# A change to a kernel

A Trainium2 kernel in Tile for eight cores. Each change is traced through the code before it is run; then its result is given, and at the end why.

## The inputs

From the reference program:

~~~python
kernel_name = 'mk_conv_seq_d1_conv_nchw256_8f67ee'
_drawn_inputs = setup_float32
def setup_float32(seed: int = 0):
    np.random.seed(seed)
    _w = jnp.asarray
    def _rec_inputs():
        import jax
        import jax.numpy as jnp
        _gk = jax.random.key(0)
        x = 7.22e-05 + 1 * jax.random.normal(jax.random.fold_in(_gk, 1), (32, 256, 32, 32), jnp.float32)
        return x
    x = _rec_inputs()
    def _L0_conv_setup():
        import jax, jax.numpy as jnp
        import numpy as np
        GROUPS = 8
        EPS = 1e-05
        def _group_norm(x, w, b):
            B, C, H, W = x.shape
            xr = x.reshape(B, GROUPS, C // GROUPS, H, W)
            mean = xr.mean(axis=(2, 3, 4), keepdims=True)
            var = xr.var(axis=(2, 3, 4), keepdims=True)
            h = (xr - mean) * jax.lax.rsqrt(var + EPS)
            h = h.reshape(B, C, H, W)
            return h * w[None, :, None, None] + b[None, :, None, None]
        key = jax.random.key(0)
        ks = jax.random.split(key, 4)
        B, C, H, W = (32, 256, 32, 32)
        x = jax.random.normal(ks[0], (B, C, H, W), dtype=jnp.float32)
        norm_w = jnp.ones((C,), dtype=jnp.float32)
        norm_b = jnp.zeros((C,), dtype=jnp.float32)
        qkv_w = jax.random.normal(ks[1], (3 * C, C), dtype=jnp.float32) * (1.0 / np.sqrt(C))
        qkv_b = jnp.zeros((3 * C,), dtype=jnp.float32)
        proj_w = jax.random.normal(ks[2], (C, C), dtype=jnp.float32) * (1.0 / np.sqrt(C))
        proj_b = jnp.zeros((C,), dtype=jnp.float32)
        return {'x': x, 'norm_w': norm_w, 'norm_b': norm_b, 'qkv_w': qkv_w, 'qkv_b': qkv_b, 'proj_w': proj_w, 'proj_b': proj_b}
    _L0_conv_all = _L0_conv_setup()
    _L0_conv_in = {k: v for k, v in _L0_conv_all.items() if k in ('norm_w', 'norm_b', 'qkv_w', 'qkv_b', 'proj_w', 'proj_b', )}
    del _L0_conv_all
    return {
        "x": x,
        "L0_conv_norm_w": _L0_conv_in["norm_w"],
        "L0_conv_norm_b": _L0_conv_in["norm_b"],
        "L0_conv_qkv_w": _L0_conv_in["qkv_w"],
        "L0_conv_qkv_b": _L0_conv_in["qkv_b"],
        "L0_conv_proj_w": _L0_conv_in["proj_w"],
        "L0_conv_proj_b": _L0_conv_in["proj_b"],
    }
def setup_float32(seed=0):
    import zlib
    import numpy as np
    out = dict(_drawn_inputs(seed))
    spreads = {'L0_conv_norm_w': (1.0, 0.2),
     'L0_conv_norm_b': (0.0, 0.1),
     'L0_conv_qkv_b': (0.0, 0.1),
     'L0_conv_proj_b': (0.0, 0.1)}
    factors = {}
    for name, (base, spread) in spreads.items():
        noise = np.random.default_rng([zlib.crc32(name.encode()), seed]).standard_normal(out[name].shape)
        drawn = base * np.exp(spread * noise) if base else spread * noise
        out[name] = jnp.asarray(drawn.astype(out[name].dtype))
    for name, factor in factors.items():
        out[name] = (out[name] * factor).astype(out[name].dtype)
    return out
def setup_inputs():
    return {k: jnp.asarray(v).astype(jnp.bfloat16) for k, v in setup_float32(0).items()}
~~~

## The kernel

This version passes the check below.

~~~python
import itertools
from concourse import mybir
from concourse import bass
from concourse.libnrt import PhysicalAddress, get_dma_mask_from_physical, logical_to_physical_core_id
from concourse.masks import make_identity
BF = mybir.dt.bfloat16
F32 = mybir.dt.float32
ALU = mybir.AluOpType
ACTF = mybir.ActivationFunctionType
ENG = mybir.EngineType
NB = 4
BLOCKS = [(b, q, 512) for b in range(NB - 1) for q in (0, 512)][:-1]
BLOCKS += [(NB - 2, q, 256) for q in (512, 768)]
BLOCKS += [(NB - 1, q, 256) for q in range(0, 1024, 256)]
NCH = len(BLOCKS)
WHOLE = 4
OWN_SEM = NCH - 2
CHUNKS = [c for n in range(NCH) for c in ([(n, (0, 1))] if n < WHOLE else [(n, (0,)), (n, (1,))])]
LN_SAFE = 40.0
def input_shard_spec():
    return {}
def target_of(arm):
    rank = arm.logical % 8
    pa = PhysicalAddress.from_phys(
        logical_to_physical_core_id(arm.logical - rank, arm.node_id_4), node_id=arm.node_id_4
    )
    return rank, pa
def kernel(tc, ins, outs):
    nc = tc.nc
    x = ins["x"].rearrange("b c h w -> b c (h w)")
    out = outs[0].rearrange("b c h w -> b c (h w)")
    with (
        tc.sbuf_pool(name="big", bufs=1) as big,
        tc.sbuf_pool(name="work", bufs=2) as work,
        tc.psum_pool(name="ps", bufs=2) as ps,
        tc.manual_schedule(engines={ENG.PE, ENG.Activation, ENG.DVE, ENG.Pool, ENG.SP}),
    ):
        land = [big.tile([128, 7, 2, nq] if n < WHOLE else [128, 2, 7, nq], BF, name=f"land{n}") for n, (_, _, nq) in enumerate(BLOCKS[:-1])]
        nq = BLOCKS[-1][2]
        tail0 = big.tile([128, 7, nq], BF, name="tail0")
        tail1 = big.tile([128, 7, nq + NCH], BF, name="tail1")
        final = big.tile([128, 2 * nq + NCH], BF, name="final")
        flags = tail1[:, :, nq:]
        mine = final[:, 2 * nq:]
        xt = [big.tile([128, 2, 1024], BF, name=f"xt{b}") for b in range(NB)]
        wqkv = big.tile([128, 6, 256], BF, name="wqkv")
        wp = big.tile([128, 2, 256], BF, name="wp")
        vrow = big.tile([14, 128], BF, name="vrow")
        nc.scalar.preload_act_table_set("natural_log_exp_and_others")
        for arm in tc.SwitchCoreId([ENG.SP, ENG.Activation], n=128):
            src = x[arm.logical % 8 * NB].rearrange("(h p) n -> p h n", p=128)
            nc.sync.dma_start(out=xt[0][:, 0:1], in_=src[:, 0:1])
            for i in range(2):
                nc.scalar.dma_start(out=xt[0][:, 1:2, i * 512:(i + 1) * 512], in_=src[:, 1:2, i * 512:(i + 1) * 512])
        def load_vec(eng, r0, name):
            src = ins[name].rearrange("(t p) -> t p", p=128)
            eng.dma_start(out=vrow[r0:r0 + src.shape[0], :], in_=src)
        w_src = ins["L0_conv_qkv_w"].rearrange("(t p) c -> p t c", p=128)
        load_vec(nc.sync, 0, "L0_conv_norm_w")
        nc.sync.dma_start(out=wqkv[:, 0:4], in_=w_src[:, 0:4])
        nc.sync.dma_start(out=wqkv[:, 4:6], in_=w_src[:, 4:6])
        nc.sync.dma_start(out=wp[:], in_=ins["L0_conv_proj_w"].rearrange("(t p) c -> p t c", p=128))
        warm = big.tile([128, 512], BF, name="warm")
        nc.vector.memset(warm[:], 0.0)
        ident = big.tile([128, 128], BF, name="ident")
        make_identity(nc, ident[:])
        load_vec(nc.gpsimd, 2, "L0_conv_norm_b")
        load_vec(nc.gpsimd, 4, "L0_conv_qkv_b")
        load_vec(nc.gpsimd, 10, "L0_conv_proj_b")
        G = big.tile([128, 128], F32, name="G")
        nc.vector.memset(G[:], 0.0)
        for g in range(4):
            nc.vector.memset(G[32 * g:32 * g + 32, 32 * g:32 * g + 32], 1.0 / 32)
        ones = big.tile([128, 128], BF, name="ones")
        nc.gpsimd.memset(ones[:], 1.0)
        spare = work.tile([128, 8, 512], BF, name="P", tag="P")
        junk = spare[:, 0:2, :].rearrange("p a n -> p (a n)")
        nc.gpsimd.memset(flags, 0.0)
        def mm_tile(dt=F32, n=512):
            return ps.tile([128, n], dt, name="mm", tag="mm", bufs=4)
        def sp_tile(dt=F32, n=2 * 512):
            return ps.tile([128, n], dt, name="sp", tag="sp", bufs=2)
        wps = sp_tile(F32, 512)
        def warm_up(k):
            for _ in range(2 * k):
                nc.tensor.matmul(wps[:, 0:256], lhsT=warm[:, 0:128], rhs=warm[:, 0:256], start=True, stop=True)
        warm_up(9)
        M32 = big.tile([128, 2, 256], F32, name="M32")
        Mbf = big.tile([128, 2, 256], BF, name="Mbf")
        W32 = big.tile([128, 2, 256], F32, name="W32")
        Wbf = big.tile([128, 2, 256], BF, name="Wbf")
        wpT = big.tile([128, 2, 256], BF, name="wpT")
        vec = big.tile([128, 12], F32, name="vec")
        vecb = big.tile([128, 12], BF, name="vecb")
        cst = big.tile([128, 4], F32, name="cst")
        vt = [big.tile([128, 8, 256], BF, name=f"vt{i}") for i in range(2)]
        state = [dict() for _ in range(NB)]
        late = []
        def flush():
            todo = sorted(late, key=lambda t: t[0])
            late.clear()
            for _, f in todo:
                f()
        def stats_dve(b, h):
            s = state[b]
            if "mv" not in s:
                s["mv"] = work.tile([128, 2, 2], F32, name="mv", tag="mv")
            st = work.tile([128, 2, 6], F32, name="st", tag="st")
            for i in range(2):
                nc.vector.bn_stats(st[:, i, :], xt[b][:, h, i * 512:(i + 1) * 512])
            nc.vector.bn_aggr(s["mv"][:, :, h], st[:].rearrange("p a s -> p (a s)"))
            mean, square = s["mv"][:, 0, h:h + 1], s["mv"][:, 1, h:h + 1]
            nc.vector.scalar_tensor_tensor(square, mean, mean, square, op0=ALU.mult, op1=ALU.add)
        def stats_act(b, h):
            s = state[b]
            if "mv" not in s:
                s["mv"] = work.tile([128, 2, 2], F32, name="mv", tag="mv")
            nc.scalar.activation(junk, xt[b][:, h, :], ACTF.Identity, scale=1.0 / 1024,
                                 accum_out=s["mv"][:, 0, h:h + 1])
            nc.scalar.activation(junk, xt[b][:, h, :], ACTF.Square, scale=1.0 / 32,
                                 accum_out=s["mv"][:, 1, h:h + 1])
        def group(b, first=None, meanwhile=None):
            s = state[b]
            gps = mm_tile(F32, 4)
            nc.tensor.matmul(gps[:], lhsT=G[:], rhs=s["mv"][:].rearrange("p s h -> p (s h)"), start=True, stop=True)
            v2 = work.tile([128, 2], F32, name="v2", tag="v2")
            r = work.tile([128, 2], F32, name="r", tag="r")
            a = work.tile([128, 2], F32, name="a", tag="a")
            gm = work.tile([128, 2], F32, name="gm", tag="gm")
            mb = work.tile([128, 2], BF, name="mb", tag="mb")
            if first:
                first()
            nc.vector.tensor_copy(gm[:], gps[:, 0:2])
            nc.vector.tensor_mul(v2[:], gm[:], gm[:])
            nc.vector.scalar_tensor_tensor(v2[:], gps[:, 2:4], 1e-5, v2[:], op0=ALU.add, op1=ALU.subtract)
            nc.scalar.activation(v2[:], v2[:], ACTF.Ln)
            nc.scalar.activation(r[:], v2[:], ACTF.Exp, scale=-0.5)
            nc.gpsimd.tensor_copy(mb[:], gm[:])
            if meanwhile:
                meanwhile()
            nc.gpsimd.tensor_tensor(a[:], r[:], vec[:, 0:2], op=ALU.mult)
            s.update(r=r, a=a, mb=mb)
        def scale_one(b, key, src, urgent=False):
            s = state[b]
            s[key] = dst = work.tile([128, 2, 256], BF, name=key, tag=key)
            for h in range(2):
                if urgent:
                    nc.vector.tensor_scalar(dst[:, h, :], src[:, h, :], s["r"][:, h:h + 1], vec[:, h:h + 1],
                                            op0=ALU.mult, op1=ALU.mult)
                else:
                    eng = nc.vector if key == "Mb" else nc.gpsimd
                    eng.tensor_scalar_mul(dst[:, h, :], src[:, h, :], s["a"][:, h:h + 1])
        def offset(b, key, w, k):
            s = state[b]
            ups = mm_tile(F32, 2)
            for h in range(2):
                for c in range(2):
                    nc.tensor.matmul(ups[:, h:h + 1], lhsT=s[w][:, c, h * 128:(h + 1) * 128],
                                     rhs=s["mb"][:, c:c + 1], start=(c == 0), stop=(c == 1))
            s[key] = u = work.tile([128, 2], F32, name=key, tag=key, bufs=3)
            nc.vector.tensor_sub(u[:], cst[:, 2 * k:2 * k + 2], ups[:])
            if k == 0:
                nc.vector.tensor_mul(u[:], u[:], s["a"][:])
        def proj_t(b, q, h):
            s = state[b]
            if "t" not in s:
                s["t"] = work.tile([128, 2, 1024], BF, name="t", tag="t")
            p = mm_tile()
            for c in range(2):
                nc.tensor.matmul(p[:], lhsT=s["Mb"][:, c, h * 128:(h + 1) * 128],
                                 rhs=xt[b][:, c, q * 512:(q + 1) * 512], start=(c == 0), stop=(c == 1))
            return p
        def evac_t(b, q, h, p):
            s = state[b]
            dst = s["t"][:, h, q * 512:(q + 1) * 512]
            if h:
                nc.vector.tensor_scalar(dst, p[:], s["a"][:, h:h + 1], s["ut"][:, h:h + 1],
                                        op0=ALU.mult, op1=ALU.add)
            else:
                nc.scalar.activation(dst, p[:], ACTF.Identity, scale=s["a"][:, h:h + 1], bias=s["ut"][:, h:h + 1])
        def proj_v(b, j):
            s = state[b]
            p = mm_tile()
            for jj in range(2):
                for c in range(2):
                    nc.tensor.matmul(p[:, jj * 256:(jj + 1) * 256],
                                     lhsT=xt[b][:, c, (2 * j + jj) * 128:(2 * j + jj + 1) * 128],
                                     rhs=s["Wb"][:, c, :], start=(c == 0), stop=(c == 1))
            dst = vt[b % 2][:, 2 * j:2 * j + 2, :]
            copy = nc.vector.tensor_copy if j % 2 else nc.scalar.copy
            late.append((0, lambda: copy(dst, p[:].rearrange("p (j n) -> p j n", j=2))))
        blk = [dict() for _ in range(NCH)]
        def scores(n):
            b, q0, nq = BLOCKS[n]
            s = state[b]
            P = work.tile([128, 8, nq], BF, name="P", tag="P")
            A = work.tile([128, 2, nq], BF, name="A", tag="A")
            D = work.tile([128, nq], BF, name="D", tag="D")
            blk[n].update(P=P, D=D)
            def add(k):
                if k == 1:
                    nc.vector.tensor_add(A[:], P[:, 0:2, :], P[:, 2:4, :])
                else:
                    nc.vector.tensor_add(A[:], A[:], P[:, 2 * k:2 * k + 2, :])
                if k == (1 if n == NCH - 1 else 3):
                    nc.vector.tensor_add(D[:], A[:, 0, :], A[:, 1, :])
            g = 1024 // nq
            for k in range(8 // g):
                sp = sp_tile()
                for jj in range(g):
                    j = g * k + jj
                    for c in range(2):
                        nc.tensor.matmul(sp[:, jj * nq:(jj + 1) * nq], lhsT=xt[b][:, c, j * 128:(j + 1) * 128],
                                         rhs=s["t"][:, c, q0:q0 + nq], start=(c == 0), stop=(c == 1))
                flush()
                nc.scalar.activation(P[:, g * k:g * k + g, :], sp[:].rearrange("p (j n) -> p j n", j=g),
                                     ACTF.Exp, scale=1.0 / 16)
                for m in range(g * k // 2, g * (k + 1) // 2):
                    if m and (n < NCH - 1 or m == 1):
                        late.append((1, lambda m=m: add(m)))
                yield
        def attend(n, cc):
            b, q0, nq = BLOCKS[n]
            P, D = blk[n]["P"], blk[n]["D"]
            last = n == NCH - 1
            if last:
                og = [final[:, 0:nq], final[:, nq:2 * nq]]
            else:
                og = work.tile([128, 2, nq], BF, name="og" if n < OWN_SEM else f"og{n}", tag="og" if n < OWN_SEM else f"og{n}",
                               bufs=3 if n < OWN_SEM else 1)
                blk[n]["og"] = og
                og = [og[:, 0, :], og[:, 1, :]]
            rz = work.tile([128, 512], F32, name="rz", tag="rz")
            def invert(zb):
                ln = work.tile([128, 512], F32, name="ln", tag="ln")
                nc.scalar.activation(ln[:, 0:nq], zb[:, 0:nq], ACTF.Ln)
                nc.scalar.activation(rz[:, 0:nq], ln[:, 0:nq], ACTF.Exp, scale=-1.0)
                late.append((3, lambda: nc.vector.tensor_reduce(
                    mine[:, n:n + 1], ln[:, 0:nq], axis=mybir.AxisListType.X, op=ALU.max, apply_absolute_value=True)))
            if last:
                xu = big.tile([128, 2, nq], F32, name="xu")
                for h in range(2):
                    nc.gpsimd.tensor_scalar(xu[:, h, :], xt[b][:, h, q0:q0 + nq], state[b]["uo"][:, h:h + 1], None, op0=ALU.add)
            def finish(h, p):
                o = work.tile([128, 512], F32, name="o", tag="o")
                if last:
                    cuts = [slice(q, q + nq // 2) for q in (0, nq // 2)]
                    for c in cuts:
                        nc.vector.tensor_mul(o[:, c], p[:, c], rz[:, c])
                    for c in cuts:
                        nc.vector.tensor_tensor(og[h][:, c], o[:, c], xu[:, h, c], op=ALU.add)
                    ship(n, (h,), cc)
                    return
                nc.vector.tensor_mul(o[:, 0:nq], p[:, 0:nq], rz[:, 0:nq])
                nc.vector.scalar_tensor_tensor(og[h], o[:, 0:nq], state[b]["uo"][:, h:h + 1],
                                               xt[b][:, h, q0:q0 + nq], op0=ALU.add, op1=ALU.add)
                hs = next(hs for m, hs in CHUNKS if m == n and h in hs)
                if h == hs[-1]:
                    ship(n, hs, cc)
            def row_sums():
                zb = mm_tile()
                parts = [D[:], *(P[:, j, :] for j in range(4, 8))] if last else [D[:]]
                for i, part in enumerate(parts):
                    nc.tensor.matmul(zb[:, 0:nq], lhsT=ones[:], rhs=part, start=(i == 0), stop=(i == len(parts) - 1))
                late.append((0, lambda: invert(zb)))
            av = []
            for h in range(2):
                p = mm_tile()
                av.append(p)
                for jq in range(2):
                    for j in range(4 * jq, 4 * jq + 4):
                        nc.tensor.matmul(p[:, 0:nq], lhsT=vt[b % 2][:, j, h * 128:(h + 1) * 128], rhs=P[:, j, :],
                                         start=(j == 0), stop=(j == 7))
                        if last and (h, j) == (0, 1):
                            row_sums()
                    if h == 0 and jq == 1:
                        if not last:
                            row_sums()
                        late.append((2, lambda p=p: finish(0, p)))
                    elif h == jq == 1:
                        late.append((2, lambda p=p: finish(1, p)))
                    yield
        owed = []
        def ship(n, hs, cc):
            b, q0, nq = BLOCKS[n]
            k = CHUNKS.index((n, hs))
            h0, h1 = hs[0], hs[-1] + 1
            last = n == NCH - 1
            if last:
                src, dst = ((final[:, 0:nq], tail0[:]), (final[:, nq:], tail1[:]))[h0]
                own, lands = final[:, 0:2 * nq].rearrange("p (h n) -> p h n", h=2), [dst[:, :, 0:nq]]
            else:
                og = blk[n]["og"]
                src, dst = (og[:], land[n][:]) if n < WHOLE else (og[:, h0, :], land[n][:, h0])
                own = og[:]
                lands = [land[n][:, :, h] if n < WHOLE else land[n][:, h] for h in hs]
            if h1 == 2:
                nc.sync.dma_start(out=out[b, :, q0:q0 + nq].rearrange("(h p) n -> p h n", p=128), in_=own)
            out_r = out.rearrange("(r b) (h p) n -> b h p r n", b=NB, p=128)
            def store(eng, r0, r1):
                for h, t in zip(hs, lands):
                    eng.dma_start(out=out_r[b, h, :, r0:r1, q0:q0 + nq], in_=t[:, r0 - 1:r1 - 1])
            split, end = n >= NCH - 2, (n, hs) == CHUNKS[-1]
            parts = [(1, 4, cc.sems[k]), (4, 8, cc.sems[k + 4])] if split else [(1, 8, cc.sems[k])]
            def expect(arm, r0, r1, sem):
                tot = 0
                for r in range(r0, r1):
                    peer = logical_to_physical_core_id(arm.logical + r, arm.node_id_4)
                    tot += get_dma_mask_from_physical(peer, arm.pa.phys).bit_count()
                cc.wait_inc(sem, tot, acquire=[dst[:, r0 - 1:r1 - 1]])
            if split and (last or h0):
                owed.append((nc.scalar, expect, store, *parts[0]))
            if last or not split:
                owed.append((nc.sync, expect, store, *parts[-1]))
            if last and not end:
                engines = [ENG.Pool]
            else:
                engines = [ENG.Pool, ENG.SP, ENG.Activation] if end else [ENG.Pool, ENG.SP]
            for arm in tc.SwitchCoreId(engines, n=128):
                rank, pa = target_of(arm)
                if rank:
                    mask = get_dma_mask_from_physical(arm.pa.phys, pa.phys)
                    done = cc.sems[len(CHUNKS) + 4 + (mask.bit_count() == 16)] if n >= OWN_SEM else None
                    sem = next(sem for r0, r1, sem in parts if r0 <= rank < r1)
                    cc.remote_dma(dst[:, rank - 1], src, remote_sem=sem, pid=pa.pnc, routing_id=pa.rid,
                                  dma_engine_mask=mask, local_sem=done)
                    if done is not None:
                        cc.wait_inc(done, mask.bit_count(), acquire_for_writing=[src], block_collective=end)
                else:
                    if n == 0:
                        cc.wait_entry_barrier(synchronizes=[*(t[:] for t in land), tail0[:], tail1[:]])
                    if split and not last:
                        for part in parts[h0:]:
                            expect(arm, *part)
                            store(nc.sync, *part[:2])
                    elif end or not last:
                        for eng, wait, put, r0, r1, sem in owed:
                            wait(arm, r0, r1, sem)
                            put(eng, r0, r1)
            if end or not split:
                owed.clear()
        def run(*streams):
            todo = [[0, k, g] for k, g in streams]
            first = todo[0]
            while todo:
                st = min(todo, key=lambda t: (t[0] + (0.1 if t is first else 0.5)) / t[1])
                st[0] += 1
                if next(st[2], "end") == "end" or st[0] == st[1]:
                    for _ in st[2]:
                        pass
                    todo.remove(st)
        with tc.collective(replica_groups=[list(range(8))], shared_outs=[*(t[:] for t in land), tail0[:], tail1[:]], sems=len(CHUNKS) + 6) as cc:
            stats_act(0, 0)
            stats_dve(0, 1)
            for b in range(1, NB):
                nc.vector.memset(xt[b][:, 0:2, 0:1], 0.0)
            for arm in tc.SwitchCoreId([ENG.SP], n=128):
                for b in range(1, NB):
                    nc.sync.dma_start(out=xt[b][:], in_=x[arm.logical % 8 * NB + b].rearrange("(h p) n -> p h n", p=128))
            mps = [mm_tile(F32, 256), sp_tile(F32, 256)]
            def product(h, o):
                nc.tensor.matmul(mps[h][:], lhsT=wqkv[:, o, h * 128:(h + 1) * 128], rhs=wqkv[:, 2 + o, :],
                                 start=(o == 0), stop=(o == 1))
            product(1, 0)
            product(1, 1)
            vps = mm_tile(BF, 16)
            nc.tensor.transpose(vps[:, 0:12], vrow[0:12, :], ident[0:12, 0:12])
            nc.vector.tensor_copy(vec[:], vps[:, 0:12])
            nc.scalar.activation(W32[:, 1, :], mps[1][:], ACTF.Copy, scale=vec[:, 1:2])
            def other_half():
                product(0, 0)
                product(0, 1)
                nc.scalar.copy(M32[:, 0, :], mps[0][:])
            def cast():
                nc.gpsimd.tensor_copy(vecb[:], vec[:])
                nc.vector.tensor_copy(Mbf[:, 1, :], mps[1][:])
                nc.gpsimd.tensor_copy(Mbf[:, 0, :], M32[:, 0, :])
            group(0, other_half, cast)
            warm_up(1)
            tps = mm_tile(BF)
            for o in range(2):
                for t in range(2):
                    nc.tensor.transpose(tps[:, o * 256 + t * 128:o * 256 + (t + 1) * 128],
                                        wp[:, t, o * 128:(o + 1) * 128], ident[:])
            warm_up(2)
            cps = mm_tile(F32, 2)
            for h in range(2):
                hs = slice(h * 128, (h + 1) * 128)
                for o in range(2):
                    nc.tensor.matmul(cps[:, h:h + 1], lhsT=wqkv[:, 2 + o, hs], rhs=vecb[:, 4 + o:5 + o],
                                     start=(o == 0), stop=False)
                for c in range(2):
                    nc.tensor.matmul(cps[:, h:h + 1], lhsT=Mbf[:, c, hs], rhs=vecb[:, 2 + c:3 + c],
                                     start=False, stop=(c == 1))
            warm_up(1)
            s = state[0]
            s["Mb"] = work.tile([128, 2, 256], BF, name="Mb", tag="Mb")
            nc.vector.tensor_scalar(s["Mb"][:, 0, :], M32[:, 0, :], s["r"][:, 0:1], vec[:, 0:1], op0=ALU.mult, op1=ALU.mult)
            nc.scalar.activation(s["Mb"][:, 1, :], W32[:, 1, :], ACTF.Copy, scale=s["r"][:, 1:2])
            nc.vector.tensor_copy(cst[:, 0:2], cps[:])
            nc.vector.tensor_copy(wpT[:], tps[:].rearrange("p (h n) -> p h n", h=2))
            offset(0, "ut", "Mb", 0)
            p00 = proj_t(0, 0, 0)
            p01 = proj_t(0, 0, 1)
            evac_t(0, 0, 0, p00)
            nc.scalar.copy(M32[:, 1, :], mps[1][:])
            evac_t(0, 0, 1, p01)
            gw = mm_tile()
            for h in range(2):
                for o in range(2):
                    nc.tensor.matmul(gw[:, h * 256:(h + 1) * 256], lhsT=wqkv[:, 4 + o, h * 128:(h + 1) * 128],
                                     rhs=wpT[:, o, :], start=(o == 0), stop=(o == 1))
            p10 = proj_t(0, 1, 0)
            p11 = proj_t(0, 1, 1)
            nc.vector.tensor_copy(W32[:], gw[:].rearrange("p (h n) -> p h n", h=2))
            evac_t(0, 1, 0, p10)
            scale_one(0, "Wb", W32, True)
            evac_t(0, 1, 1, p11)
            nc.gpsimd.tensor_copy(Wbf[:], W32[:])
            def const_v():
                cps = mm_tile(F32, 2)
                for h in range(2):
                    hs = slice(h * 128, (h + 1) * 128)
                    for o in range(2):
                        nc.tensor.matmul(cps[:, h:h + 1], lhsT=wpT[:, o, hs], rhs=vecb[:, 8 + o:9 + o],
                                         start=(o == 0), stop=False)
                    for c in range(2):
                        nc.tensor.matmul(cps[:, h:h + 1], lhsT=Wbf[:, c, hs], rhs=vecb[:, 2 + c:3 + c],
                                         start=False, stop=(c == 1))
                nc.vector.tensor_add(cst[:, 2:4], cps[:], vec[:, 10:12])
                offset(0, "uo", "Wb", 1)
                yield
            def stats(b):
                for h in range(2):
                    stats_dve(b, h)
                    yield
            def pause():
                yield
            def scales(b):
                group(b)
                yield
                scale_one(b, "Mb", M32)
                scale_one(b, "Wb", W32)
                yield
            def make_t(b):
                for q in range(2):
                    for h in range(2):
                        if q + h == 0:
                            p = proj_t(b, 0, 0)
                            offset(b, "ut", "Mb", 0)
                        else:
                            p = proj_t(b, q, h)
                        late.append((0, lambda q=q, h=h, p=p: evac_t(b, q, h, p)))
                        yield
            def make_v(b):
                for j in range(4):
                    proj_v(b, j)
                    if b and j == 1:
                        offset(b, "uo", "Wb", 1)
                    yield
            def s_len(n):
                return 8 * BLOCKS[n][2] // 1024
            for n in range(NCH):
                b, q0, nq = BLOCKS[n]
                if n == 2:
                    flush()
                streams = [(s_len(n), scores(n))]
                if n:
                    streams.append((4, attend(n - 1, cc)))
                if n == 0:
                    streams.append((5, itertools.chain(make_v(0), const_v())))
                    streams.append((3, itertools.chain(pause(), stats(1))))
                elif n == 1:
                    streams.append((7, itertools.chain(pause(), scales(1), make_t(1))))
                elif q0 == 0:
                    streams.append((4, make_v(b)))
                    if b + 1 < NB:
                        streams.append((4, itertools.chain(stats(b + 1), scales(b + 1))))
                elif q0 >= 512 and b + 1 < NB:
                    if q0 == 512:
                        ts = make_t(b + 1)
                    streams.append((nq // 128, itertools.islice(ts, nq // 128)))
                run(*streams)
            for _ in attend(NCH - 1, cc):
                flush()
            top = big.tile([128, 2], F32, name="top")
            safe = big.tile([128, 1], mybir.dt.int32, name="safe")
            nc.vector.tensor_reduce(top[:, 0:1], flags, axis=mybir.AxisListType.XY, op=ALU.max)
            nc.vector.tensor_reduce(top[:, 1:2], mine, axis=mybir.AxisListType.X, op=ALU.max)
            nc.vector.tensor_scalar(safe[:], top[:, 0:1], top[:, 1:2], LN_SAFE, op0=ALU.max, op1=ALU.is_le)
        def redo(b):
            xf = xt[0]
            nc.sync.dma_start(out=xf[:], in_=x[bass.ds(b, 1)].rearrange("o (h p) n -> p (o h) n", p=128))
            k = 0
            s = state[0] = dict()
            for h in range(2):
                stats_dve(k, h)
            group(k)
            scale_one(k, "Mb", M32)
            scale_one(k, "Wb", W32)
            offset(k, "ut", "Mb", 0)
            offset(k, "uo", "Wb", 1)
            for q in range(2):
                for h in range(2):
                    evac_t(k, q, h, proj_t(k, q, h))
            for j in range(4):
                proj_v(k, j)
                flush()
            with tc.For_i(0, 1024, 128) as q0:
                qs = bass.ds(q0, 128)
                sp = sp_tile()
                for g in range(2):
                    for c in range(2):
                        nc.tensor.matmul(sp[:, g * 512:(g + 1) * 512], lhsT=s["t"][:, c, qs],
                                         rhs=xf[:, c, g * 512:(g + 1) * 512], start=(c == 0), stop=(c == 1))
                m = work.tile([128, 1], F32, name="m", tag="m")
                z = work.tile([128, 1], F32, name="z", tag="z")
                nc.vector.tensor_reduce(m[:], sp[:], axis=mybir.AxisListType.X, op=ALU.max)
                nc.vector.tensor_scalar_mul(m[:], m[:], -1.0 / 16)
                both = work.tile([128, 8, 512], BF, name="P", tag="P")
                P = both[:, 0:2, :].rearrange("p a n -> p (a n)")
                PT = both[:, 2:4, :].rearrange("p a n -> p (a n)")
                nc.scalar.activation(P, sp[:], ACTF.Exp, scale=1.0 / 16, bias=m[:], accum_out=z[:])
                nc.vector.reciprocal(z[:], z[:])
                nc.vector.tensor_scalar_mul(P, P, z[:])
                pp = sp_tile(BF, 1024)
                for j in range(8):
                    nc.tensor.transpose(pp[:, j * 128:(j + 1) * 128], P[:, j * 128:(j + 1) * 128], ident[:])
                nc.scalar.copy(PT, pp[:])
                og = work.tile([128, 2, 128], BF, name="og", tag="og", bufs=3)
                for h in range(2):
                    av = mm_tile()
                    for j in range(8):
                        nc.tensor.matmul(av[:, 0:128], lhsT=vt[k % 2][:, j, h * 128:(h + 1) * 128],
                                         rhs=PT[:, j * 128:(j + 1) * 128], start=(j == 0), stop=(j == 7))
                    nc.vector.scalar_tensor_tensor(og[:, h, :], av[:, 0:128], s["uo"][:, h:h + 1], xf[:, h, qs],
                                                   op0=ALU.add, op1=ALU.add)
                nc.sync.dma_start(out=out[bass.ds(b, 1), :, qs].rearrange("o (h p) n -> p (o h) n", p=128), in_=og[:])
        ok = nc.values_load(safe[0:1, 0:1], min_val=0, max_val=1)
        with tc.If(ok == 0, preferred_fallthrough_block=False):
            with tc.For_i(0, NB * 8, 1) as b:
                redo(b)
~~~

## The check

Each version is built for the chip and then run in the instruction-level simulator with its race detector on. The run must end, and the outputs must be finite and agree with the reference within bounds. A version can fail by a data race, a semaphore race, a deadlock, NaN or inf, wrong values, a read of memory that it has not written, or a refusal by the build. The simulator fills memory that was never written with NaN and refuses most reads of bytes that still belong to an earlier tile. Tile gives a tile its slot at its first write; tiles of one tag take their slots in the order in which the code first writes them, while other ready work may be reordered; a deadlock over slots is found when the kernel is built.

## Change 1, to the kernel above

~~~diff
--- before.py
+++ after.py
@@ -235,7 +235,7 @@
                 ln = work.tile([128, 512], F32, name="ln", tag="ln")
                 nc.scalar.activation(ln[:, 0:nq], zb[:, 0:nq], ACTF.Ln)
                 nc.scalar.activation(rz[:, 0:nq], ln[:, 0:nq], ACTF.Exp, scale=-1.0)
-                late.append((3, lambda: nc.vector.tensor_reduce(
+                late.append((1 if last else 3, lambda: nc.vector.tensor_reduce(
                     mine[:, n:n + 1], ln[:, 0:nq], axis=mybir.AxisListType.X, op=ALU.max, apply_absolute_value=True)))
             if last:
                 xu = big.tile([128, 2, nq], F32, name="xu")
@@ -245,8 +245,9 @@
                 o = work.tile([128, 512], F32, name="o", tag="o")
                 if last:
                     cuts = [slice(q, q + nq // 2) for q in (0, nq // 2)]
-                    for c in cuts:
-                        nc.vector.tensor_mul(o[:, c], p[:, c], rz[:, c])
+                    parts = p if h else [p[:, c] for c in cuts]
+                    for c, part in zip(cuts, parts):
+                        nc.vector.tensor_mul(o[:, c], part, rz[:, c])
                     for c in cuts:
                         nc.vector.tensor_tensor(og[h][:, c], o[:, c], xu[:, h, c], op=ALU.add)
                     ship(n, (h,), cc)
@@ -263,10 +264,19 @@
                 for i, part in enumerate(parts):
                     nc.tensor.matmul(zb[:, 0:nq], lhsT=ones[:], rhs=part, start=(i == 0), stop=(i == len(parts) - 1))
                 late.append((0, lambda: invert(zb)))
-            av = []
             for h in range(2):
+                if last and h:
+                    half = nq // 2
+                    ends = [mm_tile(F32, half) for _ in range(2)]
+                    for i, p in enumerate(ends):
+                        for j in range(8):
+                            nc.tensor.matmul(p[:], lhsT=vt[b % 2][:, j, 128:256], rhs=P[:, j, i * half:(i + 1) * half],
+                                             start=(j == 0), stop=(j == 7))
+                        if i:
+                            late.append((2, lambda: finish(1, [p[:] for p in ends])))
+                        yield
+                    return
                 p = mm_tile()
-                av.append(p)
                 for jq in range(2):
                     for j in range(4 * jq, 4 * jq + 4):
                         nc.tensor.matmul(p[:, 0:nq], lhsT=vt[b % 2][:, j, h * 128:(h + 1) * 128], rhs=P[:, j, :],
@@ -465,7 +475,13 @@
                 if n == 2:
                     flush()
                 streams = [(s_len(n), scores(n))]
-                if n:
+                if n and nq < 512:
+                    before = attend(n - 1, cc)
+                    for _ in range(2):
+                        next(before)
+                        flush()
+                    streams.append((2, before))
+                elif n:
                     streams.append((4, attend(n - 1, cc)))
                 if n == 0:
                     streams.append((5, itertools.chain(make_v(0), const_v())))
~~~

### Trace

1. The hunks in order.
 - `invert`: the late priority of the `mine` reduce becomes 1 for the last block (n=10), else stays 3.
 - `finish`: for the last block the products come from `parts`, which is column slices of one PSUM tile for h=0 and a list of two APs for h=1.
 - `attend`: the list `av` goes. For `last and h`, two `mm` tiles of [128,128] F32 replace one of width 256, filled by 8 matmuls each, with one late `finish`, then `return`.
 - Main loop: for nq<512 (n=5..10), two steps of `attend(n-1)`, each followed by `flush()`, run before `scores(n)`. The rest runs as a stream of weight 2.

2. Reduce priority. BLOCKS has five blocks of 512, indices 5 and 6 at b=2 and 7..10 at b=3, so NCH=11. In the tail loop, flush 1 runs `invert`, which appends the reduce to a cleared `late`. Flush 2 holds reduce (1) and `finish(0)` (2). The reduce writes `mine[:, 10:11]`, inside `final[:, 2*nq:]`. Does it collide with the send of `final[:, 0:nq]`? The columns are disjoint, 0..255 against 522. The send that carries `mine` is `final[:, nq:]`, issued by `finish(1)` in flush 4, after the reduce. Column 9 comes from `attend(9)`: its invert is in the second pre-flush at n=10, and its reduce in the first flush of `scores(10)`. All eleven columns precede the last send. Closed.

3. `finish` with h=0: `[p[:, c] for c in cuts]` gives columns 0:128 and 128:256, as before. With h=1, the list holds two APs of 128 columns against `o[:, c]` and `rz[:, c]`, also 128 wide. Each product has one PSUM input and one SBUF input, which the Trainium skill allows VectorE. The shapes agree.

4. The two end tiles. `rhs=P[:, j, i*half:(i+1)*half]` with half=128 reads 0:128, then 128:256 of a [128,8,256] tile. `lhsT=vt[1][:, j, 128:256]` is the h=1 slice the old code formed. Each tile has start at j=0 and stop at j=7. Could the second group's start clear the first's partial sum? The tiles hold separate slots of tag `mm`, and PSUM tiles are padded to a bank, so each start clears only its own bank.

5. Closures: `lambda: finish(1, [p[:] for p in ends])` binds `p` inside the comprehension, and `ends` is not reassigned. The h=0 lambda has `p=p`, so reuse of the name `p` does not reach it. The generator yields at h0/jq0, h0/jq1, i=0 and i=1, four times. The tail loop flushes after each, so `finish(1)` is issued on the fourth before `return`. `av` has no other use in `attend`; `redo` has its own.

6. `mm` slots at the tail: four. Tiles in first-write order are p0(9), zb(9), p1(9), p0(10), zb(10), end0, end1. The p1(9) reader is appended during run(10) and issued in tail flush 1. The p0(10) reader is in flush 2 and zb(10)'s in flush 1. At end0 and end1 all older tiles have readers already issued. Live at most: end0 and end1 plus p0(10), whose product may still run. No cycle.

7. Loop change, reads of `D`. At n=5, is D(4) written before `row_sums` reads it? `late` holds `add(3)` of block 4, which writes D. The first `next(before)` issues only p0 with j=0..3. The following `flush()` runs `add(3)`, and the second `next` issues `row_sums`. So D's write precedes its read. For 256-wide blocks the last scores step appends m=2 and m=3, flushed at the same place. For block 10, D comes from `add(1)`, flushed in step k=1 of `scores(10)`, before the tail's `row_sums` at (0,1). D is covered.

8. Reads of `vt`, whose copies are also late. n=5: in run(4) keys put scores' fourth step at 3.1/4 and the others' at 3.5/4, so only the j=3 copy (rows 6,7) is unissued. The first `next` reads rows 0..3 only; the flush writes rows 6,7; the second reads 4..7. n=8: run(7) goes scores at .05, attend and make_v at .25/.125, make_v at .375, scores at .55, then make_v at .625 and .875. Copies j=2 and j=3 (rows 4..7) are pending. The first `next` of `attend(7)` reads rows 0..3, copied by j=0 and j=1 and flushed at .55. The flush then issues rows 4..7 before they are read. This was the tightest place, and it holds by the split at jq.

9. `mm` pressure in front of the pre-steps. At n=8 p1(6), v2 and v3 are pending with readers in `late`; p0(7) is the fourth tile. The flush issues a copy of v2 on ScalarE, and of v3 and `finish(1)` on VectorE, all depending on earlier PE work. At n=5 pending are p1(3) and v3, then p0(4). At n=6 pending are p1(4) and one projection, then p0(5). Within run(7): v0, p1(6), v1 and the `offset` tile make four, p0(6) and zb(6) having had readers issued in the pre-flushes. The immediate `tensor_sub` in `offset` thus finds its PE input able to get a slot. No deadlock.

10. Work tags. P(n) takes the slot of P(n-2), whose readers in `attend(n-2)` were issued by run(n-1): the stream of 2 drains the rest of `before` at st[0]==2. `rz`, `ln` and `o` have two slots. The first pre-flush runs `finish(1)` of n-2 with rz(n-2); the second writes rz(n-1). The reduce on ln(n-2) was flushed earlier. `uo` of b=2 comes from run(4) and of b=3 from run(7), before the first `finish` that reads it. `t` of b=3: q=0 parts are flushed by n=6, and q=1 parts by the first pre-flush at n=7.

11. Semaphores and collectives. Ship order stays (n-2, second half), (n-1, first half) and so on; `CHUNKS.index`, `parts`, `owed` and `done` are untouched. For n>=9 each local increment is waited for on Pool before the next send, as printed. Stores on SP still follow their `expect`. The input loads were issued before any of these waits.

12. Weighing: no fault found. The riskiest new access is the early read of `vt[1]` by `attend(7)` ahead of the pending copies, closed by `for j in range(4 * jq, 4 * jq + 4)` with the `flush()` between the two `next` calls. Next is `mm` slot pressure, which peaks at four with readers able to run. The forecast is a pass.

Verdict before the run: it passes the check (chance of passing: 88 in 100).

### Result

The version passed the check.

## Why change 1 passed

A near version read memory that it had not written, or went out of bounds:

~~~text
concourse.bass_interp.WorkerFailure: Worker process crashed during simulation: 2 (exit code 1), 3 (exit code 1), 4 (exit code 1), 5 (exit code 1), 6 (exit code 1), 7 (exit code 1), 8 (exit code 1)
Worker 2 raised RuntimeError: Attempt to read data for sbuf tensor D_1794 (id: 106) accessed memory that's potentially conflicting with
- D_1425 (line 198, id: 78)
(The other workers' errors are in this exception's `raised`, and on stderr.)
~~~

From that version to this one:

~~~diff
--- before.py
+++ after.py
@@ -480,4 +480,5 @@
                     for _ in range(2):
                         next(before)
+                        flush()
                     streams.append((2, before))
                 elif n:
~~~

The easiest break is the new pre-run of `attend(n - 1, cc)` before `scores(n)`. The last step of `scores(4)` leaves `add(3)`, the first write of D for block 4, in `late`. Blocks 5 to 9 leave their `add(3)` there too. The second `next(before)` calls `row_sums`, whose matmul reads `D[:]`. The `flush()` inside `for _ in range(2)` issues that write between the two steps, so the code issues the write before the read.

The near version lacks only that line. Its `row_sums` is issued with the write still in `late`, and the message refuses a read of `D_1794` because it conflicts with the earlier tile `D_1425`. The tag `D` has two slots. The block is not named; it is likely block 4, the first to take this path.

The same line also issues pending `vt` copies: j=3 before `attend(4)` reads rows 4 to 7, and j=2 and j=3 before `attend(7)` does. Without it those reads would precede the copies in the code; no run reports that effect.

The deciding rule is in the code and the message: a deferred first write must be issued before its read. The original kernel instead interleaves `attend` with `scores(n)`, whose first step flushes before the second attend step.

The trace in hindsight. The forecast was right. Step 7 decided it: `flush()` issues `add(3)` before `row_sums` reads D, which the near run confirms; step 8 adds the same ordering for `vt`. False, step 11: "each local increment is waited for on Pool before the next send". `block_collective=end` is true only for the last chunk; the other waits for n>=9 execute nothing and guard later writes of their source. False, step 1: "one of width 256". `mm_tile()` is 512 wide, and 256 columns are used. Step 6 undercounts with "Live at most": the Ln that reads zb(10) is issued by then but need not have run, so zb(10) can be live beside p0(10), end0 and end1, which the four slots still hold. The pass settles the doubts over `mm` slots and deferred work for this check only; a chip was not run.

To carry over. When a generator is advanced ahead of the loop that flushes deferred work, list the writes still in the queue and check that each is issued before the advanced step that reads it, first writes of pool tiles above all.
